# A change to a kernel

A Trainium2 kernel in raw Bass. Each change is traced through the code before it is run; then its result is given, and at the end why.

## The inputs

From the reference program:

~~~python
kernel_name = 'mk_early_fusion_d1_tok_img512_r4_c38b35'
~~~

The reference program's inputs, by name, type and shape:

~~~text
x: float32 [128, 3, 224, 224]
txt: float32 [128, 32, 128]
L0_tok_W: float32 [128, 2352]
L0_tok_b: float32 [128]
L0_tok_class_token: float32 [1, 128]
L0_tok_pos_embed: float32 [65, 128]
L0_attn_wq: complex64 [8, 16, 16]
L0_attn_wk: complex64 [8, 16, 16]
L0_attn_wv: complex64 [8, 16, 16]
L0_attn_w1: complex64 [128, 128]
L0_attn_w2: complex64 [128, 128]
L0_attn_gn_scale: float32 [128]
L0_attn_gn_bias: float32 [128]
L0_ffn_ln1_g: float32 [128]
L0_ffn_ln1_b: float32 [128]
L0_ffn_Wq: float32 [128, 128]
L0_ffn_bq: float32 [128]
L0_ffn_Wk: float32 [128, 128]
L0_ffn_bk: float32 [128]
L0_ffn_Wv: float32 [128, 128]
L0_ffn_bv: float32 [128]
L0_ffn_Wo: float32 [128, 128]
L0_ffn_bo: float32 [128]
L0_ffn_gate_W: float32 [128, 8]
L0_ffn_gate_b: float32 [8]
L0_ffn_W1: float32 [8, 128, 512]
L0_ffn_b1: float32 [8, 512]
L0_ffn_W2: float32 [8, 512, 128]
L0_ffn_b2: float32 [8, 128]
~~~

## The kernel

This version passes the check below. Parts that the changes do not touch are left out, as marked.

~~~python
from contextlib import ExitStack
import concourse.bass as bass
from concourse import mybir
import numpy as np
F32 = mybir.dt.float32
BF16 = mybir.dt.bfloat16
I32 = mybir.dt.int32
U32 = mybir.dt.uint32
ALU = mybir.AluOpType
ACT = mybir.ActivationFunctionType
AX = mybir.AxisListType
P = 128
B, CH, IMG, PATCH = 128, 3, 224, 28
NPATCH = (IMG // PATCH) ** 2
TXT = 32
S = 1 + NPATCH + TXT
H, DH = 8, 16
E, FF = 8, 512
G = 4
NG = B // G
N = G * S
NPG = G * NPATCH
IN_D = CH * PATCH * PATCH
KC = -(-IN_D // P)
KTAIL = IN_D - (KC - 1) * P
XP = [0, 6, 12, 18, KC]
FB = FF // P
HB = 48
ROW = 2 * P + 2
REG = B * S + P
SLOTS = 6
NT = -(-(B * S // P + E) // SLOTS) * SLOTS
PACK = FF + FB + P
NO_TOKEN = 1 << 20
EPS = 1e-5
def _pack(*fields):
    at, n = {}, 0
    for name, width in fields:
        at[name] = (n, width)
        n += width
    return at, n
CONST, CONST_W = _pack(
# ... lines 43 to 46 left out
WEIGHT, WEIGHT_W = _pack(
    ("wqr_t", P), ("wqi_t", P), ("wkr_t", P), ("wki_t", P), ("wvr_t", P), ("wvi_t", P),
    ("w1", P), ("w2", P), ("Wq", P), ("Wk", P), ("Wv", P), ("Wo_t", P), ("gate_W", E), ("gate_b", E))
COLUMN = ["tok_b", "cls", "gn_scale", "gn_bias", "ln1_g", "ln1_b", "bq", "bk", "bv", "bo"]
BANKS = {
# ... lines 52 to 58 left out
LAG = {"A": 0, "B": 1, "C": 2}
MIDDLE = [
# ... lines 61 to 65 left out
EARLY = 3
CHUNKS = {("A.scores", 0): (0, 1, 0, 1), ("A.scores", 1): (0, 1, 0, 1), ("A.scores", 2): (0, 1, 0, 1),
# ... lines 68 to 78 left out
BANK_OF = {use: bank for bank, uses in BANKS.items() for use in uses}
def fills(i, use):
    uses = BANKS[BANK_OF[use]]
    upto = uses[:uses.index(use) + 1]
    if not isinstance(i, int):
        return i * len(uses) + (len(upto) - sum(LAG[u[0]] for u in uses))
    before = sum(min(max(i - LAG[u[0]], 0), NG) for u in uses)
    return before + sum(0 <= i - LAG[u[0]] < NG for u in upto)
def later(i, stage):
    return not (isinstance(i, int) and i <= LAG[stage])
def fusion(nc, x_main, x_tail, w_main, w_tail, txt_t, pos_t, consts, weights, columns, token_no,
           exp_w1, exp_w2, no_token, out, rows, table):
    with ExitStack() as ctx:
        con = ctx.enter_context(nc.sbuf_tensor("con", [P, CONST_W], F32))
        w1e = ctx.enter_context(nc.sbuf_tensor("w1e", [P, E, PACK], F32))
        w2e = ctx.enter_context(nc.sbuf_tensor("w2e", [P, E, FB * P], F32))
        run = ctx.enter_context(nc.sbuf_tensor("run", [P, E], F32))
        blank = ctx.enter_context(nc.sbuf_tensor("blank", [P, ROW], F32))
        banks = {n: ctx.enter_context(nc.psum_tensor(f"bank_{n}", [P, 512], F32)) for n in BANKS}
        s_ew = ctx.enter_context(nc.semaphore("expert_weights_loaded"))
        s_scat = ctx.enter_context(nc.semaphore("rows_scattered"))
        s_blank = ctx.enter_context(nc.semaphore("blank_rows_written"))
        place_tokens(nc, banks, con, w1e, w2e, run, blank, s_ew, s_scat, s_blank,
                     x_main, x_tail, w_main, w_tail, txt_t, pos_t, consts, weights, columns, token_no,
                     exp_w1, exp_w2, no_token, rows)
        run_experts(nc, banks, con, w1e, w2e, run, blank, s_ew, s_scat, s_blank, rows, table, out)
def place_tokens(nc, banks, con, w1e, w2e, run, blank, s_ew, s_scat, s_blank,
                 x_main, x_tail, w_main, w_tail, txt_t, pos_t, consts, weights, columns, token_no,
                 exp_w1, exp_w2, no_token, rows):
    with ExitStack() as ctx:
        def sb(name, shape, dt=F32):
            return ctx.enter_context(nc.sbuf_tensor(name, shape, dt))
        def sem(name):
            return ctx.enter_context(nc.semaphore(name))
        def const(name, n=P):
            o, w = CONST[name]
            return con[0:n, o:o + w]
        def weight(name, n=P):
            o, w = WEIGHT[name]
            return wts[0:n, o:o + w]
        def column(name):
            k = COLUMN.index(name)
            return col[:, k:k + 1]
# ... lines 122 to 169 left out
        lidx = sb("lidx", [S, G, E])
        imin = sb("imin", [S, G])
        onehot = sb("onehot", [S, G + 1, E], BF16)
        place = sb("place", [S, G, E])
        placef = sb("placef", [S, G])
        placei = sb("placei", [S, G], I32)
        end_f = sb("end_f", [P, E])
        end_i = sb("end_i", [P, E], I32)
        filled = {n: sem(f"filled_{n}") for n in BANKS}
        drained = {n: sem(f"drained_{n}") for n in BANKS}
        s_x = [sem(f"x_loaded{k}") for k in range(4)]
        s_xused = [sem(f"x_used{k}") for k in range(4)]
        s_w, s_c, s_txt, s_blankin = sem("wtok_loaded"), sem("constants_loaded"), sem("txt_loaded"), sem("blank_loaded")
        s_neg, s_mm, s_made, s_zero = sem("neg_wqi_ready"), sem("weight_products"), sem("weights_made"), sem("vector_set_up")
        s_txtin = sem("txt_in_h0")
        s_sqa, s_lna = sem("squares_a"), sem("logs_a")
        s_eg, s_eg1, s_lng, s_sig = sem("exp_minus_g"), sem("one_plus_exp"), sem("log_one_plus_exp"), sem("sigmoid_ready")
        s_mixa, s_yn = sem("sequence_mixed"), sem("yn_ready")
        s_sqy, s_lny = sem("squares_y"), sem("logs_y")
        s_sqb, s_lnb = sem("squares_b"), sem("logs_b")
        s_sqc, s_lnc = sem("squares_c"), sem("logs_c")
        s_mx, s_prob, s_rden = sem("row_max_ready"), sem("prob_ready"), sem("reciprocal_sums")
        s_zn = sem("z2_normalised")
        s_th, s_route, s_onehot, s_gl, s_lexp = sem("th_ready"), sem("route_step"), sem("onehot_ready"), sem("logits_shifted"), sem("logits_exp")
        s_end = sem("end_rows")
        s_turn = sem("pool_turn")
        def use(pe, i, name):
            n = fills(i, name) - 1
            if not (isinstance(n, int) and n == 0):
                pe.wait_ge(drained[BANK_OF[name]], n)
            return banks[BANK_OF[name]]
        def full(eng, i, name):
            eng.wait_ge(filled[BANK_OF[name]], fills(i, name))
            return banks[BANK_OF[name]]
        def read(eng, i, name):
            eng.wait_ge(drained[BANK_OF[name]], fills(i, name))
        def done(ins, name):
            ins.then_inc(filled[BANK_OF[name]], 1)
        def drain(ins, name):
            ins.then_inc(drained[BANK_OF[name]], 1)
        def bodies(eng, body):
            body(0, True, False, False)
            body(1, True, True, False)
            body(2, True, True, True)
            with eng.Fori(3, NG - 1) as i:
                body(i, True, True, True)
            body(NG - 1, True, True, True)
            body(NG, False, True, True)
            body(NG + 1, False, False, True)
        block = ctx.enter_context(nc.Block())
        @block.sync
        def _(sp):
            sp.dma_start(con[:], consts).then_inc(s_c, 16)
            sp.dma_start(wts[:], weights).then_inc(s_c, 16)
            sp.dma_start(col[:], columns).then_inc(s_c, 16)
            sp.dma_start(pos[:], pos_t).then_inc(s_c, 16)
            sp.dma_start(tokno[:], token_no).then_inc(s_c, 16)
            sp.dma_start(wtok[:, 0:KC - 1, :], w_main).then_inc(s_w, 16)
            sp.dma_start(wtok[0:KTAIL, KC - 1, :], w_tail).then_inc(s_w, 16)
            def load_x(i, k):
                if k < 3:
                    src = x_main[bass.ds(i, 1), :, XP[k]:XP[k + 1], :].rearrange("g p c n -> (g p) c n")
                    dst = x_sb[:, XP[k]:XP[k + 1], :]
                else:
                    src = x_tail[bass.ds(i, 1), :, :].rearrange("g p n -> (g p) n")
                    dst = x_sb[0:KTAIL, KC - 1, :]
                sp.dma_start(dst, src).then_inc(s_x[k], 16)
            for k in range(4):
                load_x(0, k)
            def load_txt(i):
                sp.dma_start(txt[:], txt_t[bass.ds(i, 1), :, :, :].rearrange("n p g t -> (n p) g t")).then_inc(s_txt, 16)
            load_txt(0)
            sp.dma_start(blank[:], no_token).then_inc(s_blankin, 16)
            sp.wait_ge(s_blankin, 16)
            sp.dma_start(rows[E * REG:E * REG + P, :], blank[:]).then_inc(s_blankin, 16)
            def load_group(i):
                for k in range(4):
                    sp.wait_ge(s_xused[k], i)
                    load_x(i, k)
                sp.wait_ge(s_txtin, i)
                load_txt(i)
            load_group(1)
            sp.dma_start(w1e[:], exp_w1).then_inc(s_ew, 16)
            sp.dma_start(w2e[:], exp_w2).then_inc(s_ew, 16)
            with sp.Fori(2, NG) as i:
                load_group(i)
        @block.tensor
        def _(pe):
            def embed(i, c0, c1):
                if c0 == 0 and later(i, "A"):
                    pe.wait_ge(drained["emb"], i)
                for c in range(c0, c1):
                    if c in XP:
                        pe.wait_ge(s_x[XP.index(c)], (i + 1) * 16)
                    k = P if c < KC - 1 else KTAIL
                    mm = pe.matmul(banks["emb"][:, 0:NPG], wtok[0:k, c, :], x_sb[0:k, c, :],
                                   start=(c == 0), stop=(c == KC - 1))
                    if c + 1 in XP:
                        mm.then_inc(s_xused[XP.index(c + 1) - 1], 1)
            def product(i, name, lhs, rhs):
                ps = use(pe, i, name)
                done(pe.matmul(ps[:, 0:N], lhs, rhs, start=True, stop=True), name)
            pe.wait_ge(s_c, 80)
            pe.wait_ge(s_neg, 1)
            s0, s1, s2 = banks["s0"], banks["s1"], banks["s2"]
# ... lines 275 to 279 left out
            pe.matmul(s1[:, P:2 * P], weight("wvi_t"), const("minus_center_head"), start=True, stop=True)
            pe.matmul(s2[:, 0:P], weight("Wo_t"), const("center"), start=True, stop=True).then_inc(s_mm, 1)
            pe.wait_ge(s_made, 1)
            pe.matmul(s2[:, P:P + 1], woc[:], column("bv"), start=True, stop=False)
            pe.matmul(s2[:, P:P + 1], const("center"), column("bo"), start=False, stop=True).then_inc(s_mm, 1)
            pe.wait_ge(s_zero, 1)
            pe.wait_ge(s_w, 32)
            embed(0, 0, KC)
            def a_scores(i, k, fill):
                for g in range(4):
                    name = f"A.scores{k}.{g}"
                    ps = use(pe, i, name)
                    pair = slice(32 * g, 32 * g + 32)
                    t = slice(k * S, (k + 1) * S)
                    done(pe.matmul(ps[0:S, 0:4 * S], xn[pair, t], qm[pair, :, t], start=True, stop=True), name)
                    fill(CHUNKS["A.scores", k][g])
# ... lines 296 to 324 left out
            def b_probs_t(i, k, fill):
                for g in range(4):
                    name = f"B.probs_t{k}.{g}"
                    ps = use(pe, i, name)
                    pe.wait_ge(s_prob, (i - 1) * 8 + 4 * k + g + 1)
                    for j in range(4):
                        t = slice(j * S, (j + 1) * S)
                        mm = pe.transpose(ps[0:S, t], prob[:, k, g, t], const("ident")[0:S, 0:S])
                    done(mm, name)
                    fill(CHUNKS["B.probs_t", k][g])
# ... lines 335 to 359 left out
            def b_hrows(i, k, fill):
                ps = use(pe, i, "B.hrows")
                for c in range(4):
                    mm = pe.transpose(ps[0:S, c * P:(c + 1) * P], h1[:, c * S:(c + 1) * S], const("ident"))
                done(mm, "B.hrows")
# ... lines 365 to 374 left out
            def a_yvar(i, k, fill):
                pe.wait_ge(s_sqy, i + 1)
                product(i, "A.yvar", const("mean_head"), sqa[:])
            def a_out(i, k, fill):
                fill(KC)
                pe.wait_ge(s_yn, i + 1)
                product(i, "A.out", weight("w2"), yn[:])
            def b_wo(i, k, fill):
                read(pe, i, "B.o")
                product(i, "B.wo", woc[:], o2[:])
            def c_var2(i, k, fill):
                pe.wait_ge(s_sqc, i - 1)
                product(i, "C.var2", const("mean"), sqc[:])
            def b_v(i, k, fill):
                ps = use(pe, i, "B.v")
                for c in range(4):
                    mm = pe.matmul(ps[0:S, c * P:(c + 1) * P], x2[:, c * S:(c + 1) * S], weight("Wv"),
                                   start=True, stop=True)
                done(mm, "B.v")
            def a_gate(i, k, fill):
                product(i, "A.gate", weight("w1"), xn[:])
# ... lines 396 to 410 left out
            def body(i, a, b, c):
                ahead = [0]
                def fill(n):
                    if a and not (isinstance(i, int) and i == NG - 1):
                        embed(i + 1, ahead[0], min(ahead[0] + n, KC))
                        ahead[0] = min(ahead[0] + n, KC)
                if b:
                    read(pe, i - 1, "A.out")
                    product(i, "B.center", const("center"), h1[:])
                if a:
                    pe.wait_ge(drained["emb"], i + 1)
                    pe.wait_ge(s_txtin, i + 1)
                    product(i, "A.center", const("center"), h0[:].rearrange("p g s -> p (g s)"))
                if b:
                    pe.wait_ge(s_sqb, i)
                    product(i, "B.var", const("mean"), sqb[:])
                if a:
                    pe.wait_ge(s_sqa, i + 1)
                    product(i, "A.var", const("mean"), sqa[:])
                fill(EARLY)
                if b:
                    read(pe, i, "B.center")
                    product(i, "B.q", weight("Wq"), x2[:])
                    product(i, "B.k", weight("Wk"), x2[:])
                if a:
                    read(pe, i, "A.center")
                    product(i, "A.qr", ar[:], xn[:])
                    product(i, "A.qi", ai[:], xn[:])
                if a:
                    for half in range(2):
                        ps = use(pe, i, f"A.v{half}")
                        for k in range(2):
                            t = (2 * half + k) * S
                            mm = pe.matmul(ps[0:S, k * 2 * P:(k + 1) * 2 * P], xn[:, t:t + S], vc[:],
                                           start=True, stop=True)
                        done(mm, f"A.v{half}")
                if a:
                    read(pe, i, "A.qr")
                    read(pe, i, "A.qi")
                if b:
                    read(pe, i, "B.q")
                    read(pe, i, "B.k")
                for step, k in MIDDLE:
                    if {"A": a, "B": b, "C": c}[step[0]]:
                        steps[step](i, k, fill)
            bodies(pe, body)
        @block.scalar
        def _(act):
            act.preload_act_table_set("natural_log_exp_and_others")
            act.wait_ge(s_c, 80)
            act.mul(neg_wqi[:], weight("wqi_t"), -1.0).then_inc(s_neg, 1)
            act.mul(bq4[:], column("bq"), 0.25)
            act.mul(bko[:, 0:1], column("bk"), const("even"))
# ... lines 464 to 469 left out
            act.copy(vc[:], banks["s1"][:, 0:2 * P])
            act.copy(woc[:], banks["s2"][:, 0:P]).then_inc(s_made, 1)
            act.wait_ge(s_mm, 2)
            act.copy(bo2[:], banks["s2"][:, P:P + 1]).then_inc(s_made, 1)
            act.wait_ge(s_made, 2)
            act.wait_ge(s_zero, 1)
            def square(i, name, dst, s):
                ps = full(act, i, name)
                act.activation(dst, ps[:, 0:N], ACT.Square).then_inc(s, 1)
            def rstd(i, n, name, dst, s_ln):
                ps = full(act, i, name)
                act.activation(dst, ps[:, 0:N], ACT.Ln, bias=const("eps")).then_inc(s_ln, 1)
                act.wait_ge(s_ln, n)
                drain(act.activation(dst, dst, ACT.Exp, scale=-0.5), name)
            def values(i, name, dst):
                ps = full(act, i, name)
                drain(act.copy(dst, ps[0:S, 0:512].rearrange("p (q e) -> p q e", e=DH)), name)
            def body(i, a, b, c):
# ... lines 488 to 509 left out
                for step, k in MIDDLE:
# ... lines 511 to 539 left out
                    if step == "B.hrows" and b:
                        if c:
                            act.wait_ge(s_scat, 16 * G * (i - 1))
                        ps = full(act, i, "B.hrows")
                        drain(act.copy(row_sb[:, :, P:2 * P], ps[0:S, 0:512].rearrange("p (c w) -> p c w", c=G)),
# ... lines 545 to 557 left out
        def _(dve):
            dve.memset(vp[:], 0.0)
            dve.memset(vp2[:], 0.0)
            dve.memset(onehot[:], 0.0)
            dve.wait_ge(s_c, 80)
            dve.tensor_scalar(h0[:, :, 0], pos[:, 0:1].to_broadcast([P, G]), column("cls"), None, ALU.mult)
            dve.tensor_copy(run[:], const("run0")).then_inc(s_zero, 1)
            dve.wait_ge(s_zero, 1)
            dve.wait_ge(s_made, 2)
            def tokens(i):
                dve.wait_ge(s_xused[3], i + 1)
                drain(dve.scalar_tensor_tensor(
                    out=h0[:, :, 1:1 + NPATCH],
                    in0=banks["emb"][:, 0:NPG].rearrange("p (g n) -> p g n", g=G), scalar=column("tok_b"),
                    in1=pos[:, 1:1 + NPATCH].unsqueeze(1).to_broadcast([P, G, NPATCH]),
                    op0=ALU.add, op1=ALU.mult), "A.tokens")
            def body(i, a, b, c):
# ... lines 575 to 592 left out
                for step, k in MIDDLE:
                    if step == "B.v" and c:
                        read(dve, i, "C.var2")
                        dve.scalar_tensor_tensor(out=z2[:], in0=z2[:], scalar=column("ln1_g"), in1=rsc[:],
                                                 op0=ALU.mult, op1=ALU.mult).then_inc(s_zn, 1)
                        dve.wait_ge(s_zn, i - 1)
                        dve.tensor_scalar(th[:], z2[:], column("ln1_b"), None, ALU.add).then_inc(s_th, 1)
                    if step == "A.gate" and a:
                        dve.wait_ge(s_eg, i + 1)
                        dve.tensor_scalar(sig[:], sig[:], 1e19, 1.0, ALU.min, ALU.add).then_inc(s_eg1, 1)
                    if step == "A.scores" and a:
                        if k >= 2:
# ... lines 605 to 619 left out
                    if step == "B.scores" and b:
                        for g in range(4):
                            name = f"B.scores{k}.{g}"
                            ps = full(dve, i, name)[0:S, 0:4 * S].rearrange("p (j t) -> p j t", j=4)
                            mg = mx[:, 4 * k + g, :]
                            dve.tensor_reduce(mg, ps, AX.X, ALU.max).then_inc(s_mx, 1)
                            dve.wait_ge(s_mx, m * 8 + 4 * k + g + 1)
                            drain(dve.tensor_tensor(
                                prob[:, k, g, :].rearrange("p (j t) -> p j t", j=4), ps,
                                mg.unsqueeze(2).to_broadcast([S, 4, S]), ALU.subtract), name)
                    if step == "A.mix" and k == 1 and c:
                        choose(i)
                    if step == "C.rank" and c:
                        place_rows(i)
                    if step == "A.yvar" and a:
                        read(dve, i, "A.yvar")
                        drain(dve.scalar_tensor_tensor(out=yn[:], in0=banks["x"][:, 0:N], scalar=column("gn_scale"),
                                                       in1=rsa[:], op0=ALU.mult, op1=ALU.mult), "A.y")
                        read(dve, i, "A.y")
                        dve.scalar_tensor_tensor(out=yn[:], in0=yn[:], scalar=column("gn_bias"), in1=gate[:],
                                                 op0=ALU.add, op1=ALU.mult).then_inc(s_yn, 1)
                    if step == "B.mix" and k == 1 and b:
                        dve.wait_ge(s_rden, i)
                        ps = full(dve, i, "B.o")
# ... lines 644 to 653 left out
                    if step == "B.wo" and b:
                        ps = full(dve, i, "B.wo")
                        drain(dve.scalar_tensor_tensor(out=z2[:], in0=ps[:, 0:N], scalar=bo2[:], in1=x2[:],
                                                       op0=ALU.add, op1=ALU.add), "B.wo")
            def step(m, ins, k):
                ins.then_inc(s_route, 1)
                dve.wait_ge(s_route, m * 9 + k)
            def over(ap):
                return ap.unsqueeze(2).to_broadcast([S, G, E])
            def by_expert(ap):
                return ap.rearrange("p (g e) -> p g e", g=G)
            def choose(i):
                m = i - 2
                ps = full(dve, i, "C.logits")
                drain(dve.tensor_tensor(lg[:], by_expert(ps[0:S, 0:G * E]),
                                        weight("gate_b", S).unsqueeze(1).to_broadcast([S, G, E]), ALU.add), "C.logits")
                read(dve, i, "C.logits")
                step(m, dve.tensor_reduce(lmax[:], lg[:], AX.X, ALU.max), 1)
                dve.tensor_tensor(lg[:], lg[:], over(lmax[:]), ALU.subtract).then_inc(s_gl, 1)
                dve.wait_ge(s_gl, m + 1)
                step(m, dve.tensor_scalar(lidx[:], lg[:], 0.0, -float(E), ALU.is_equal, ALU.mult), 2)
                step(m, dve.tensor_tensor(lidx[:], lidx[:], by_expert(const("expert8", S)), ALU.add), 3)
                step(m, dve.tensor_reduce(imin[:], lidx[:], AX.X, ALU.min), 4)
                dve.tensor_tensor(onehot[:, 0:G, :], by_expert(const("expert", S)), over(imin[:]),
                                  ALU.is_equal).then_inc(s_onehot, 1)
            def place_rows(i):
                m = i - 2
                if later(i, "C"):
                    dve.wait_ge(s_scat, 16 * G * m)
                dve.tensor_copy(row_sb[:].bitcast(I32)[:, :, 2 * P + 1], tokno[0:S, bass.ds(m * G, G)])
                dve.wait_ge(s_lexp, m + 1)
                step(m, dve.tensor_reduce(lsum[:], lexp[:], AX.X, ALU.add), 5)
                dve.reciprocal(row_sb[:, :, 2 * P], lsum[:])
                ps = full(dve, i, "C.rank")
                dve.wait_ge(s_onehot, m + 1)
                step(m, dve.tensor_tensor(place[:], by_expert(ps[0:S, 0:G * E]),
                                          run[0:S, :].unsqueeze(1).to_broadcast([S, G, E]), ALU.add), 6)
                drain(dve.tensor_tensor(run[:], run[:], ps[:, G * E:(G + 1) * E], ALU.add), "C.rank")
                step(m, dve.tensor_tensor(place[:], place[:], onehot[:, 0:G, :], ALU.mult), 7)
                step(m, dve.tensor_reduce(placef[:], place[:], AX.X, ALU.add), 8)
                step(m, dve.tensor_copy(placei[:], placef[:]), 9)
            tokens(0)
            bodies(dve, body)
            read(dve, NG + 1, "C.rank")
            dve.tensor_scalar(end_f[:], run[:], const("row"), None, ALU.add).then_inc(s_end, 1)
            dve.wait_ge(s_end, 1)
            dve.tensor_copy(end_i[:], end_f[:]).then_inc(s_end, 1)
        @block.gpsimd
        def _(pool):
            def text(i):
                pool.wait_ge(s_txt, (i + 1) * 16)
                pool.sem_inc(s_turn, 1)
                pool.tensor_copy(h0[:, :, 1 + NPATCH:S], txt[:]).then_inc(s_txtin, 1)
            def body(i, a, b, c):
                if c:
                    m = i - 2
                    pool.wait_ge(s_route, m * 9 + 9)
                    pool.sem_inc(s_turn, 1)
                    read(pool, i, "C.trows")
                    pool.sem_inc(s_turn, 1)
                    read(pool, i - 1, "B.hrows")
                    pool.sem_inc(s_turn, 1)
                    for c in range(G):
                        pool.indirect_dma_start(
                            out=rows[:, :], out_offset=bass.IndirectOffsetOnAxis(ap=placei[:, c:c + 1], axis=0),
                            in_=row_sb[:, c, :], in_offset=None).then_inc(s_scat, 16)
                if a and not (isinstance(i, int) and i == NG - 1):
                    read(pool, i, "A.out")
                    pool.sem_inc(s_turn, 1)
                    text(i + 1)
            text(0)
            bodies(pool, body)
            pool.wait_ge(s_end, 2)
            pool.wait_ge(s_blankin, 16)
            for e in range(E):
                pool.indirect_dma_start(
                    out=rows[:, :], out_offset=bass.IndirectOffsetOnAxis(ap=end_i[:, e:e + 1], axis=0),
                    in_=blank[:], in_offset=None).then_inc(s_blank, 16)
            pool.wait_ge(s_blankin, 32)
            pool.wait_ge(s_blank, 16 * E)
            pool.wait_ge(s_scat, 16 * B)
            pool.wait_ge(s_ew, 32)
def run_experts(nc, banks, con, w1e, w2e, run, blank, s_ew, s_scat, s_blank, rows, table, out):
    with ExitStack() as ctx:
        def sb(name, shape, dt=F32):
            return ctx.enter_context(nc.sbuf_tensor(name, shape, dt))
        def sem(name):
            return ctx.enter_context(nc.semaphore(name))
        def const(name, n=P):
            o, w = CONST[name]
            return con[0:n, o:o + w]
        cnt_f = sb("cnt_f", [P, E])
        cnt_i = sb("cnt_i", [P, E], I32)
        tiles = sb("tiles", [P, E])
        last = sb("last", [P, E])
        from_ = sb("from_", [P, E])
        past = sb("past", [P, E])
        mine = sb("mine", [P, E])
        first_row = sb("first_row", [P, E])
        tcol = sb("tcol", [P, 4])
        tab_i = sb("tab_i", [P, 2], I32)
        tab = sb("tab", [1, NT + SLOTS, 2], I32)
        row = sb("row", [P, SLOTS, ROW])
        w1b = sb("w1b", [P, SLOTS, PACK])
        t_t = sb("t_t", [P, SLOTS, P])
        hid = sb("hid", [P, SLOTS, FB, P])
        y = sb("y", [P, SLOTS, P])
        yo = sb("yo", [P, SLOTS, P])
        tok = sb("tok", [P, SLOTS, 1], I32)
        s_tab, s_tabd, s_tabin = sem("table_step"), sem("table_in_dram"), sem("table_loaded")
        s_row = [sem(f"rows_loaded{s}") for s in range(SLOTS)]
        s_tp, s_in = sem("tile_transposed"), sem("t_t_and_weights_ready")
        s_m1, s_gelu = sem("hidden_product"), sem("hidden_ready")
        s_m2, s_y, s_yo = sem("output_product"), sem("y_biased"), sem("yo_ready")
        s_out = [sem(f"out_written{s}") for s in range(SLOTS)]
        s_turn = sem("pool_turn2")
        bank_t, bank_h, bank_o = ("z", "w"), ("x", "y"), ("s0", "s1")
        LAST = NT // SLOTS - 1
        block = ctx.enter_context(nc.Block())
        @block.sync
        def _(sp):
            sp.wait_ge(s_tab, 13)
            sp.dma_start(table, tab_i[0:NT, :]).then_inc(s_tabd, 16)
            sp.wait_ge(s_tabd, 16)
            sp.dma_start(tab[:, 0:NT, :], table.rearrange("(o j) w -> o j w", o=1)).then_inc(s_tabin, 16)
            sp.wait_ge(s_tabin, 16)
            def load(n, s):
                if later(n, "A"):
                    sp.wait_ge(s_yo, SLOTS * n + s + 1 - SLOTS)
                first = sp.value_load(tab[0:1, bass.ds(SLOTS * n + s, 1), 0], min_val=0, max_val=E * REG)
                sp.dma_start(row[:, s, :], rows[bass.ds(first, P), :]).then_inc(s_row[s], 16)
            for s in range(SLOTS):
                load(0, s)
            with sp.Fori(1, LAST + 1) as n:
                for s in range(SLOTS):
                    load(n, s)
            for s in range(SLOTS):
                sp.wait_ge(s_out[s], 16 * (LAST + 1))
        def steps(eng, step, ahead):
            def four(n, last=False):
                for s in range(SLOTS):
                    step(n, s, [not last or s + k < SLOTS for k in range(ahead + 1)])
            four(0)
            four(1)
            with eng.Fori(2, LAST) as n:
                four(n)
            four(LAST, True)
        def after(n, s, k):
            return n + (s + k) // SLOTS, (s + k) % SLOTS
        @block.tensor
        def _(pe):
            pe.wait_ge(s_tabin, 16)
            def tile_t(n, s):
                pe.wait_ge(s_row[s], 16 * (n + 1))
                pe.transpose(banks[bank_t[s % 2]][:, 0:P], row[:, s, 0:P], const("ident")).then_inc(s_tp, 1)
            def hidden(n, s):
                j = SLOTS * n + s
                pe.wait_ge(s_in, 2 * (j + 1))
                for f in range(FB):
                    mm = pe.matmul(banks[bank_h[s % 2]][:, f * P:(f + 1) * P], w1b[:, s, f * P:(f + 1) * P],
                                   t_t[:, s, :], start=True, stop=True)
                mm.then_inc(s_m1, 1)
            def output(n, s, e):
                j = SLOTS * n + s
                if not (isinstance(n, int) and n == 0 and s < 2):
                    pe.wait_ge(s_y, j - 1)
                w = w2e[:, bass.ds(e, 1), :].rearrange("p o f -> p (o f)")
                for f in range(FB):
                    pe.wait_ge(s_gelu, FB * j + f + 1)
                    mm = pe.matmul(banks[bank_o[s % 2]][:, 0:P], hid[:, s, f, :], w[:, f * P:(f + 1) * P],
                                   start=(f == 0), stop=(f == FB - 1))
                mm.then_inc(s_m2, 1)
            def step(n, s, more):
                e = pe.value_load(tab[0:1, bass.ds(SLOTS * n + s, 1), 1], min_val=0, max_val=E - 1)
                if more[2]:
                    tile_t(*after(n, s, 2))
                if more[1]:
                    hidden(*after(n, s, 1))
                output(n, s, e)
            tile_t(0, 0)
            tile_t(0, 1)
            hidden(0, 0)
            steps(pe, step, 2)
        @block.scalar
        def _(act):
            act.preload_act_table(ACT.Gelu_apprx_tanh)
            def step(n, s, more):
                act.wait_ge(s_m1, SLOTS * n + s + 1)
                for f in range(FB):
                    act.activation(hid[:, s, f, :], banks[bank_h[s % 2]][:, f * P:(f + 1) * P], ACT.Gelu_apprx_tanh,
                                   bias=w1b[:, s, FF + f:FF + f + 1]).then_inc(s_gelu, 1)
            steps(act, step, 0)
        @block.vector
        def _(dve):
            count = [0]
            def step(ins):
                count[0] += 1
                ins.then_inc(s_tab, 1)
                dve.wait_ge(s_tab, count[0])
            step(dve.tensor_tensor(cnt_f[:], run[:], const("run0"), ALU.subtract))
            step(dve.tensor_scalar(cnt_i[:], cnt_f[:], float(P - 1), None, ALU.add))
            step(dve.tensor_scalar(cnt_i[:], cnt_i[:], 7, None, ALU.arith_shift_right))
            step(dve.tensor_copy(tiles[:], cnt_i[:]))
            step(dve.tensor_tensor_scan(last[:], const("ones")[:, 0:E], tiles[:], 0.0, ALU.mult, ALU.add))
            step(dve.tensor_tensor(from_[:], last[:], tiles[:], ALU.subtract))
            step(dve.tensor_scalar(past[:], last[:], const("row"), None, ALU.is_le))
            dve.tensor_reduce(tcol[:, 0:1], past[:], AX.X, ALU.add)
            step(dve.tensor_scalar(mine[:], from_[:], const("row"), None, ALU.is_le))
            dve.tensor_tensor(mine[:], mine[:], past[:], ALU.subtract)
            dve.tensor_scalar(from_[:], from_[:], const("row"), -float(P), ALU.subtract, ALU.mult)
            step(dve.tensor_scalar(tcol[:, 2:3], tcol[:, 0:1], float(E), float(E * REG), ALU.is_equal, ALU.mult))
            step(dve.tensor_tensor(first_row[:], from_[:], const("run0"), ALU.add))
            step(dve.tensor_tensor(first_row[:], first_row[:], mine[:], ALU.mult))
            step(dve.tensor_reduce(tcol[:, 1:2], first_row[:], AX.X, ALU.add))
            dve.tensor_scalar(tab_i[:, 1:2], tcol[:, 0:1], float(E - 1), None, ALU.min)
            step(dve.tensor_tensor(tab_i[:, 0:1], tcol[:, 1:2], tcol[:, 2:3], ALU.add))
            assert count[0] == 13
            dve.wait_ge(s_tabin, 16)
            def tile_in(n, s):
                e = dve.value_load(tab[0:1, bass.ds(SLOTS * n + s, 1), 1], min_val=0, max_val=E - 1)
                dve.wait_ge(s_tp, SLOTS * n + s + 1)
                dve.tensor_copy(t_t[:, s, :], banks[bank_t[s % 2]][:, 0:P]).then_inc(s_in, 1)
                dve.tensor_copy(w1b[:, s, :],
                                w1e[:, bass.ds(e, 1), :].rearrange("p o f -> p (o f)")).then_inc(s_in, 1)
            def result(n, s):
                j = SLOTS * n + s
                dve.wait_ge(s_m2, j + 1)
                dve.tensor_tensor(y[:, s, :], banks[bank_o[s % 2]][:, 0:P], w1b[:, s, FF + FB:], ALU.add).then_inc(s_y, 1)
                if later(n, "A"):
                    dve.wait_ge(s_out[s], 16 * n)
                dve.wait_ge(s_row[s], 16 * (n + 1))
                dve.tensor_copy(tok[:, s, :], row[:, s, 2 * P + 1:2 * P + 2].bitcast(I32))
                dve.wait_ge(s_y, j + 1)
                dve.scalar_tensor_tensor(out=yo[:, s, :], in0=y[:, s, :], scalar=row[:, s, 2 * P:2 * P + 1],
                                         in1=row[:, s, P:2 * P], op0=ALU.mult, op1=ALU.add).then_inc(s_yo, 1)
            def step(n, s, more):
                if more[2]:
                    tile_in(*after(n, s, 2))
                if s or not isinstance(n, int) or n:
                    result(*after(n, s, -1))
            tile_in(0, 0)
            tile_in(0, 1)
            steps(dve, step, 2)
            result(LAST, SLOTS - 1)
        @block.gpsimd
        def _(pool):
            with pool.Fori(0, LAST + 1) as n:
                for s in range(SLOTS):
                    pool.wait_ge(s_yo, SLOTS * n + s + 1)
                    pool.sem_inc(s_turn, 1)
                    pool.indirect_dma_start(out=out, out_offset=bass.IndirectOffsetOnAxis(ap=tok[:, s, :], axis=0),
                                            in_=yo[:, s, :], in_offset=None, bounds_check=B * S - 1,
                                            oob_is_err=False).then_inc(s_out[s], 16)
def kernel(x, txt, L0_tok_W, L0_tok_b, L0_tok_class_token, L0_tok_pos_embed, L0_attn_wq, L0_attn_wk, L0_attn_wv,
# ... lines 908 to 924 left out
    def put(name, a):
        o, w = CONST[name]
        c[:a.shape[0], o:o + w] = a
# ... lines 928 to 949 left out
    put("eps", np.full((P, 1), EPS))
    put("expert", np.tile(np.arange(E), (P, G)))
    put("expert8", np.tile(np.arange(E) + E, (P, G)))
    put("run0", np.tile(np.arange(E) * REG, (P, 1)))
    put("row", np.arange(P)[:, None])
    token_no = (np.minimum(np.arange(P), S - 1)[:, None] + np.arange(B)[None, :] * S).astype(np.int32)
    blank = np.zeros((P, ROW), f)
    blank.view(np.int32)[:, 2 * P + 1] = NO_TOKEN
    w = np.zeros((P, WEIGHT_W), f)
    def lay(name, a):
        o, n = WEIGHT[name]
        w[:, o:o + n] = a
    def plane(a, k):
        a = np.ascontiguousarray(a)
        return a.view(f).reshape(a.shape + (2,))[..., k]
# ... lines 965 to 979 left out
        L0_ffn_bq, L0_ffn_bk, L0_ffn_bv, L0_ffn_bo)], axis=1))
    exp_w1 = np.zeros((P, E, PACK), f)
# ... lines 982 to 984 left out
    exp_w2 = np.ascontiguousarray(np.asarray(L0_ffn_W2).reshape(E, FB, P, P).transpose(2, 0, 1, 3).reshape(P, E, FF))
    nc = _bacc.Bacc("TRN2", target_bir_lowering=False, num_devices=1)
    arrays, args = {}, []
    for name, a in (("x_main", x_main), ("x_tail", x_tail), ("w_main", w_main), ("w_tail", w_tail), ("txt_t", txt_t),
                    ("pos_t", pos_t), ("consts", c), ("weights", w), ("columns", columns), ("token_no", token_no),
                    ("exp_w1", exp_w1), ("exp_w2", exp_w2), ("no_token", blank)):
        arrays[f"in_{name}"] = a
        args.append(nc.dram_tensor(f"in_{name}", a.shape, mybir.dt.from_np(a.dtype), kind="ExternalInput").ap())
    out = nc.dram_tensor("out_tokens", (B * S, P), F32, kind="ExternalOutput").ap()
    rows = nc.dram_tensor("expert_rows", (E * REG + P, ROW), F32, kind="Internal").ap()
    table = nc.dram_tensor("tile_table", (NT, 2), I32, kind="Internal").ap()
    fusion(nc, *args, out, rows, table)
    r = _run(nc, [arrays], core_ids=[0])
    return r.results[0]["out_tokens"].reshape(B, S, P)
~~~

## The check

Each version is built for the chip and then run in the instruction-level simulator with its race detector on. The run must end, and the outputs must be finite and agree with the reference within bounds. A version can fail by a data race, a semaphore race, a deadlock, NaN or inf, wrong values, a read of memory that it has not written, or a refusal by the build. The simulator fills memory that was never written with NaN and refuses most reads of bytes that still belong to an earlier tile.

## Change 1, to the kernel above

~~~diff
--- before.py
+++ after.py
@@ -28,8 +28,9 @@
 HB = 48
 ROW = 2 * P + 2
 REG = B * S + P
-SLOTS = 6
-NT = -(-(B * S // P + E) // SLOTS) * SLOTS
+SLOTS = 8
+NT = -(-((B * S + E * (P - 1)) // P) // SLOTS) * SLOTS
+LEFT = G * S + P
 PACK = FF + FB + P
 NO_TOKEN = 1 << 20
 EPS = 1e-5
@@ -87,22 +88,22 @@
 def later(i, stage):
     return not (isinstance(i, int) and i <= LAG[stage])
 def fusion(nc, x_main, x_tail, w_main, w_tail, txt_t, pos_t, consts, weights, columns, token_no,
-           exp_w1, exp_w2, no_token, out, rows, table):
+           exp_w1, exp_w2, no_token, out, rows):
     with ExitStack() as ctx:
         con = ctx.enter_context(nc.sbuf_tensor("con", [P, CONST_W], F32))
         w1e = ctx.enter_context(nc.sbuf_tensor("w1e", [P, E, PACK], F32))
         w2e = ctx.enter_context(nc.sbuf_tensor("w2e", [P, E, FB * P], F32))
         run = ctx.enter_context(nc.sbuf_tensor("run", [P, E], F32))
-        blank = ctx.enter_context(nc.sbuf_tensor("blank", [P, ROW], F32))
+        tab = ctx.enter_context(nc.sbuf_tensor("tab", [P, 2, NT], I32))
         banks = {n: ctx.enter_context(nc.psum_tensor(f"bank_{n}", [P, 512], F32)) for n in BANKS}
         s_ew = ctx.enter_context(nc.semaphore("expert_weights_loaded"))
         s_scat = ctx.enter_context(nc.semaphore("rows_scattered"))
         s_blank = ctx.enter_context(nc.semaphore("blank_rows_written"))
-        place_tokens(nc, banks, con, w1e, w2e, run, blank, s_ew, s_scat, s_blank,
+        place_tokens(nc, banks, con, w1e, w2e, run, tab, s_ew, s_scat, s_blank,
                      x_main, x_tail, w_main, w_tail, txt_t, pos_t, consts, weights, columns, token_no,
                      exp_w1, exp_w2, no_token, rows)
-        run_experts(nc, banks, con, w1e, w2e, run, blank, s_ew, s_scat, s_blank, rows, table, out)
-def place_tokens(nc, banks, con, w1e, w2e, run, blank, s_ew, s_scat, s_blank,
+        run_experts(nc, banks, con, w1e, w2e, tab, rows, out)
+def place_tokens(nc, banks, con, w1e, w2e, run, tab, s_ew, s_scat, s_blank,
                  x_main, x_tail, w_main, w_tail, txt_t, pos_t, consts, weights, columns, token_no,
                  exp_w1, exp_w2, no_token, rows):
     with ExitStack() as ctx:
@@ -173,13 +174,22 @@
         place = sb("place", [S, G, E])
         placef = sb("placef", [S, G])
         placei = sb("placei", [S, G], I32)
-        end_f = sb("end_f", [P, E])
-        end_i = sb("end_i", [P, E], I32)
+        run_i = sb("run_i", [P, E], I32)
+        cnt_f = sb("cnt_f", [P, E])
+        cnt_i = sb("cnt_i", [P, E], I32)
+        tiles = sb("tiles", [P, E])
+        last = sb("last", [P, E])
+        from_ = sb("from_", [P, E])
+        past = sb("past", [P, E])
+        mine = sb("mine", [P, E])
+        first_row = sb("first_row", [P, E])
+        tcol = sb("tcol", [P, 4])
+        spread = sb("spread", [P, 2, NT])
         filled = {n: sem(f"filled_{n}") for n in BANKS}
         drained = {n: sem(f"drained_{n}") for n in BANKS}
         s_x = [sem(f"x_loaded{k}") for k in range(4)]
         s_xused = [sem(f"x_used{k}") for k in range(4)]
-        s_w, s_c, s_txt, s_blankin = sem("wtok_loaded"), sem("constants_loaded"), sem("txt_loaded"), sem("blank_loaded")
+        s_w, s_c, s_txt = sem("wtok_loaded"), sem("constants_loaded"), sem("txt_loaded")
         s_neg, s_mm, s_made, s_zero = sem("neg_wqi_ready"), sem("weight_products"), sem("weights_made"), sem("vector_set_up")
         s_txtin = sem("txt_in_h0")
         s_sqa, s_lna = sem("squares_a"), sem("logs_a")
@@ -191,7 +201,8 @@
         s_mx, s_prob, s_rden = sem("row_max_ready"), sem("prob_ready"), sem("reciprocal_sums")
         s_zn = sem("z2_normalised")
         s_th, s_route, s_onehot, s_gl, s_lexp = sem("th_ready"), sem("route_step"), sem("onehot_ready"), sem("logits_shifted"), sem("logits_exp")
-        s_end = sem("end_rows")
+        s_run = sem("run_before_the_last_group")
+        s_tab, s_spread, s_tabm = sem("table_step"), sem("table_spread"), sem("table_product")
         s_turn = sem("pool_turn")
         def use(pe, i, name):
             n = fills(i, name) - 1
@@ -239,9 +250,6 @@
             def load_txt(i):
                 sp.dma_start(txt[:], txt_t[bass.ds(i, 1), :, :, :].rearrange("n p g t -> (n p) g t")).then_inc(s_txt, 16)
             load_txt(0)
-            sp.dma_start(blank[:], no_token).then_inc(s_blankin, 16)
-            sp.wait_ge(s_blankin, 16)
-            sp.dma_start(rows[E * REG:E * REG + P, :], blank[:]).then_inc(s_blankin, 16)
             def load_group(i):
                 for k in range(4):
                     sp.wait_ge(s_xused[k], i)
@@ -253,6 +261,11 @@
             sp.dma_start(w2e[:], exp_w2).then_inc(s_ew, 16)
             with sp.Fori(2, NG) as i:
                 load_group(i)
+            sp.dma_start(rows[E * REG:E * REG + P, :], no_token[0:P, :]).then_inc(s_blank, 16)
+            sp.wait_ge(s_run, 1)
+            for e in range(E):
+                first = sp.value_load(run_i[0:1, e:e + 1], min_val=e * REG, max_val=e * REG + (NG - 1) * G * S)
+                sp.dma_start(rows[bass.ds(first, LEFT), :], no_token).then_inc(s_blank, 16)
         @block.tensor
         def _(pe):
             def embed(i, c0, c1):
@@ -454,6 +467,10 @@
                     if {"A": a, "B": b, "C": c}[step[0]]:
                         steps[step](i, k, fill)
             bodies(pe, body)
+            pe.wait_ge(s_spread, 1)
+            read(pe, NG, BANKS["s0"][-1])
+            pe.matmul(banks["s0"][:, 0:2 * NT], const("ones"), spread[:].rearrange("p k j -> p (k j)"),
+                      start=True, stop=True).then_inc(s_tabm, 1)
         @block.scalar
         def _(act):
             act.preload_act_table_set("natural_log_exp_and_others")
@@ -631,6 +648,9 @@
                         choose(i)
                     if step == "C.rank" and c:
                         place_rows(i)
+                        if isinstance(i, int) and i == NG:
+                            read(dve, i, "C.rank")
+                            dve.tensor_copy(run_i[:], run[:]).then_inc(s_run, 1)
                     if step == "A.yvar" and a:
                         read(dve, i, "A.yvar")
                         drain(dve.scalar_tensor_tensor(out=yn[:], in0=banks["x"][:, 0:N], scalar=column("gn_scale"),
@@ -694,10 +714,32 @@
                 step(m, dve.tensor_copy(placei[:], placef[:]), 9)
             tokens(0)
             bodies(dve, body)
+            count = [0]
+            def made(ins):
+                count[0] += 1
+                ins.then_inc(s_tab, 1)
+                dve.wait_ge(s_tab, count[0])
             read(dve, NG + 1, "C.rank")
-            dve.tensor_scalar(end_f[:], run[:], const("row"), None, ALU.add).then_inc(s_end, 1)
-            dve.wait_ge(s_end, 1)
-            dve.tensor_copy(end_i[:], end_f[:]).then_inc(s_end, 1)
+            made(dve.tensor_tensor(cnt_f[:], run[:], const("run0"), ALU.subtract))
+            made(dve.tensor_scalar(cnt_i[:], cnt_f[:], float(P - 1), None, ALU.add))
+            made(dve.tensor_scalar(cnt_i[:], cnt_i[:], 7, None, ALU.arith_shift_right))
+            made(dve.tensor_copy(tiles[:], cnt_i[:]))
+            made(dve.tensor_tensor_scan(last[:], const("ones")[:, 0:E], tiles[:], 0.0, ALU.mult, ALU.add))
+            made(dve.tensor_tensor(from_[:], last[:], tiles[:], ALU.subtract))
+            made(dve.tensor_scalar(past[:], last[:], const("row"), None, ALU.is_le))
+            dve.tensor_reduce(tcol[:, 0:1], past[:], AX.X, ALU.add)
+            made(dve.tensor_scalar(mine[:], from_[:], const("row"), None, ALU.is_le))
+            dve.tensor_tensor(mine[:], mine[:], past[:], ALU.subtract)
+            dve.tensor_scalar(from_[:], from_[:], const("row"), -float(P), ALU.subtract, ALU.mult)
+            made(dve.tensor_scalar(tcol[:, 2:3], tcol[:, 0:1], float(E), float(E * REG), ALU.is_equal, ALU.mult))
+            made(dve.tensor_tensor(first_row[:], from_[:], const("run0"), ALU.add))
+            made(dve.tensor_tensor(first_row[:], first_row[:], mine[:], ALU.mult))
+            dve.tensor_scalar(tcol[:, 3:4], tcol[:, 0:1], float(E - 1), None, ALU.min)
+            made(dve.tensor_reduce(tcol[:, 1:2], first_row[:], AX.X, ALU.add))
+            dve.tensor_scalar(spread[:, 0, :], const("ident")[:, 0:NT], tcol[:, 1:2], tcol[:, 2:3], ALU.mult, ALU.bypass)
+            dve.tensor_scalar(spread[:, 1, :], const("ident")[:, 0:NT], tcol[:, 3:4], None, ALU.mult).then_inc(s_spread, 1)
+            dve.wait_ge(s_tabm, 1)
+            dve.tensor_copy(tab[:], banks["s0"][:, 0:2 * NT].rearrange("p (k j) -> p k j", k=2))
         @block.gpsimd
         def _(pool):
             def text(i):
@@ -707,6 +749,9 @@
             def body(i, a, b, c):
                 if c:
                     m = i - 2
+                    if isinstance(i, int) and i == NG + 1:
+                        pool.wait_ge(s_blank, 16 * (E + 1))
+                        pool.sem_inc(s_turn, 1)
                     pool.wait_ge(s_route, m * 9 + 9)
                     pool.sem_inc(s_turn, 1)
                     read(pool, i, "C.trows")
@@ -723,17 +768,9 @@
                     text(i + 1)
             text(0)
             bodies(pool, body)
-            pool.wait_ge(s_end, 2)
-            pool.wait_ge(s_blankin, 16)
-            for e in range(E):
-                pool.indirect_dma_start(
-                    out=rows[:, :], out_offset=bass.IndirectOffsetOnAxis(ap=end_i[:, e:e + 1], axis=0),
-                    in_=blank[:], in_offset=None).then_inc(s_blank, 16)
-            pool.wait_ge(s_blankin, 32)
-            pool.wait_ge(s_blank, 16 * E)
             pool.wait_ge(s_scat, 16 * B)
             pool.wait_ge(s_ew, 32)
-def run_experts(nc, banks, con, w1e, w2e, run, blank, s_ew, s_scat, s_blank, rows, table, out):
+def run_experts(nc, banks, con, w1e, w2e, tab, rows, out):
     with ExitStack() as ctx:
         def sb(name, shape, dt=F32):
             return ctx.enter_context(nc.sbuf_tensor(name, shape, dt))
@@ -742,17 +779,6 @@
         def const(name, n=P):
             o, w = CONST[name]
             return con[0:n, o:o + w]
-        cnt_f = sb("cnt_f", [P, E])
-        cnt_i = sb("cnt_i", [P, E], I32)
-        tiles = sb("tiles", [P, E])
-        last = sb("last", [P, E])
-        from_ = sb("from_", [P, E])
-        past = sb("past", [P, E])
-        mine = sb("mine", [P, E])
-        first_row = sb("first_row", [P, E])
-        tcol = sb("tcol", [P, 4])
-        tab_i = sb("tab_i", [P, 2], I32)
-        tab = sb("tab", [1, NT + SLOTS, 2], I32)
         row = sb("row", [P, SLOTS, ROW])
         w1b = sb("w1b", [P, SLOTS, PACK])
         t_t = sb("t_t", [P, SLOTS, P])
@@ -760,7 +786,6 @@
         y = sb("y", [P, SLOTS, P])
         yo = sb("yo", [P, SLOTS, P])
         tok = sb("tok", [P, SLOTS, 1], I32)
-        s_tab, s_tabd, s_tabin = sem("table_step"), sem("table_in_dram"), sem("table_loaded")
         s_row = [sem(f"rows_loaded{s}") for s in range(SLOTS)]
         s_tp, s_in = sem("tile_transposed"), sem("t_t_and_weights_ready")
         s_m1, s_gelu = sem("hidden_product"), sem("hidden_ready")
@@ -772,15 +797,10 @@
         block = ctx.enter_context(nc.Block())
         @block.sync
         def _(sp):
-            sp.wait_ge(s_tab, 13)
-            sp.dma_start(table, tab_i[0:NT, :]).then_inc(s_tabd, 16)
-            sp.wait_ge(s_tabd, 16)
-            sp.dma_start(tab[:, 0:NT, :], table.rearrange("(o j) w -> o j w", o=1)).then_inc(s_tabin, 16)
-            sp.wait_ge(s_tabin, 16)
             def load(n, s):
                 if later(n, "A"):
                     sp.wait_ge(s_yo, SLOTS * n + s + 1 - SLOTS)
-                first = sp.value_load(tab[0:1, bass.ds(SLOTS * n + s, 1), 0], min_val=0, max_val=E * REG)
+                first = sp.value_load(tab[0:1, 0, bass.ds(SLOTS * n + s, 1)], min_val=0, max_val=E * REG)
                 sp.dma_start(row[:, s, :], rows[bass.ds(first, P), :]).then_inc(s_row[s], 16)
             for s in range(SLOTS):
                 load(0, s)
@@ -802,7 +822,6 @@
             return n + (s + k) // SLOTS, (s + k) % SLOTS
         @block.tensor
         def _(pe):
-            pe.wait_ge(s_tabin, 16)
             def tile_t(n, s):
                 pe.wait_ge(s_row[s], 16 * (n + 1))
                 pe.transpose(banks[bank_t[s % 2]][:, 0:P], row[:, s, 0:P], const("ident")).then_inc(s_tp, 1)
@@ -824,7 +843,7 @@
                                    start=(f == 0), stop=(f == FB - 1))
                 mm.then_inc(s_m2, 1)
             def step(n, s, more):
-                e = pe.value_load(tab[0:1, bass.ds(SLOTS * n + s, 1), 1], min_val=0, max_val=E - 1)
+                e = pe.value_load(tab[0:1, 1, bass.ds(SLOTS * n + s, 1)], min_val=0, max_val=E - 1)
                 if more[2]:
                     tile_t(*after(n, s, 2))
                 if more[1]:
@@ -845,32 +864,8 @@
             steps(act, step, 0)
         @block.vector
         def _(dve):
-            count = [0]
-            def step(ins):
-                count[0] += 1
-                ins.then_inc(s_tab, 1)
-                dve.wait_ge(s_tab, count[0])
-            step(dve.tensor_tensor(cnt_f[:], run[:], const("run0"), ALU.subtract))
-            step(dve.tensor_scalar(cnt_i[:], cnt_f[:], float(P - 1), None, ALU.add))
-            step(dve.tensor_scalar(cnt_i[:], cnt_i[:], 7, None, ALU.arith_shift_right))
-            step(dve.tensor_copy(tiles[:], cnt_i[:]))
-            step(dve.tensor_tensor_scan(last[:], const("ones")[:, 0:E], tiles[:], 0.0, ALU.mult, ALU.add))
-            step(dve.tensor_tensor(from_[:], last[:], tiles[:], ALU.subtract))
-            step(dve.tensor_scalar(past[:], last[:], const("row"), None, ALU.is_le))
-            dve.tensor_reduce(tcol[:, 0:1], past[:], AX.X, ALU.add)
-            step(dve.tensor_scalar(mine[:], from_[:], const("row"), None, ALU.is_le))
-            dve.tensor_tensor(mine[:], mine[:], past[:], ALU.subtract)
-            dve.tensor_scalar(from_[:], from_[:], const("row"), -float(P), ALU.subtract, ALU.mult)
-            step(dve.tensor_scalar(tcol[:, 2:3], tcol[:, 0:1], float(E), float(E * REG), ALU.is_equal, ALU.mult))
-            step(dve.tensor_tensor(first_row[:], from_[:], const("run0"), ALU.add))
-            step(dve.tensor_tensor(first_row[:], first_row[:], mine[:], ALU.mult))
-            step(dve.tensor_reduce(tcol[:, 1:2], first_row[:], AX.X, ALU.add))
-            dve.tensor_scalar(tab_i[:, 1:2], tcol[:, 0:1], float(E - 1), None, ALU.min)
-            step(dve.tensor_tensor(tab_i[:, 0:1], tcol[:, 1:2], tcol[:, 2:3], ALU.add))
-            assert count[0] == 13
-            dve.wait_ge(s_tabin, 16)
             def tile_in(n, s):
-                e = dve.value_load(tab[0:1, bass.ds(SLOTS * n + s, 1), 1], min_val=0, max_val=E - 1)
+                e = dve.value_load(tab[0:1, 1, bass.ds(SLOTS * n + s, 1)], min_val=0, max_val=E - 1)
                 dve.wait_ge(s_tp, SLOTS * n + s + 1)
                 dve.tensor_copy(t_t[:, s, :], banks[bank_t[s % 2]][:, 0:P]).then_inc(s_in, 1)
                 dve.tensor_copy(w1b[:, s, :],
@@ -953,7 +948,7 @@
     put("run0", np.tile(np.arange(E) * REG, (P, 1)))
     put("row", np.arange(P)[:, None])
     token_no = (np.minimum(np.arange(P), S - 1)[:, None] + np.arange(B)[None, :] * S).astype(np.int32)
-    blank = np.zeros((P, ROW), f)
+    blank = np.zeros((LEFT, ROW), f)
     blank.view(np.int32)[:, 2 * P + 1] = NO_TOKEN
     w = np.zeros((P, WEIGHT_W), f)
     def lay(name, a):
@@ -992,7 +987,6 @@
         args.append(nc.dram_tensor(f"in_{name}", a.shape, mybir.dt.from_np(a.dtype), kind="ExternalInput").ap())
     out = nc.dram_tensor("out_tokens", (B * S, P), F32, kind="ExternalOutput").ap()
     rows = nc.dram_tensor("expert_rows", (E * REG + P, ROW), F32, kind="Internal").ap()
-    table = nc.dram_tensor("tile_table", (NT, 2), I32, kind="Internal").ap()
-    fusion(nc, *args, out, rows, table)
+    fusion(nc, *args, out, rows)
     r = _run(nc, [arrays], core_ids=[0])
     return r.results[0]["out_tokens"].reshape(B, S, P)
~~~

### Trace

1. The hunks in order.
- Constants: `SLOTS` 6→8, new `NT` formula, `LEFT = G * S + P`.
- `fusion`: `table` and `blank` go; `tab` [P, 2, NT] int32 becomes shared by both phases.
- `place_tokens` buffers: `end_f`/`end_i` go; `run_i`, table temporaries, `tcol` and `spread` [P, 2, NT] come in.
- Semaphores: `s_blankin`, `s_end` go; `s_run`, `s_tab`, `s_spread`, `s_tabm` come in.
- SP: the early blank load and store go; nine DRAM-to-DRAM writes of `no_token` into `rows` come after the loads.
- PE: one matmul into bank `s0`, columns 0:2*NT.
- DVE: `run_i` copy at `i == NG`; table arithmetic moved here; `spread`, then `tab` copied from PSUM.
- Pool: wait on `s_blank` before the last group's scatter; final blank scatters go.
- `run_experts`: table steps and the DRAM round trip go; indices become `tab[0:1, 0/1, ...]`.
- Host: `blank` has LEFT rows; the `table` tensor goes.

2. Sizes. S = 1+64+32 = 97, G = 4, NG = 32, B*S = 12416 = 97*128, REG = 12544. Old NT = ceil(105/6)*6 = 108. New NT: (12416 + 8*127)//128 = 13432//128 = 104, already 13*8. The sum of ceil(c_e/128) over eight experts is at most 104, so live tiles fit. `LAST` = 12, and the trips 0, 1, Fori(2,12), 12 cover 13 trips of eight. 2*NT = 208 fp32 columns fit one 512-column bank. `ident[:, 0:104]` lies inside 128 columns.

3. Space. The slot buffers of the second phase are row 8256, w1b 20608, t_t 4096, hid 16384, y 4096, yo 4096, tok 32: 57568 bytes. The visible residents are w1e 20608, w2e 16384, run 32, tab 832. `con` is not fully visible, but it would have to be enormous to reach the limit. First-phase growth is below 2 KiB. No space fault follows.

4. Do the blank rows cover what is read? At `i == NG`, m = 30, and `read(dve, i, "C.rank")` waits for the `run` update before `run_i` is copied. So `run_i` holds the end after groups 0..30. SP writes 516 rows from there. The last group adds at most 388 rows and tile rounding at most 127 more: 515 rows. The maximum start, e*12544 + 31*388 = e*12544 + 12028, plus 516 equals (e+1)*12544 exactly, so region e+1 is untouched. The last expert stops before `E * REG`, whose 128 rows have their own write. Coverage is complete.

5. Could a blank write land over a real row? Groups up to 30 scatter below `run_i`, disjoint from the blank. Group 31 is scattered at `i == NG + 1`, after `pool.wait_ge(s_blank, 16 * (E + 1))` = 144. Increments are 16 for the trash rows plus 8*16 = 144, so only completion of all nine meets it. The Trainium skill states that the full increment means landed data. Closed.

6. Is there a cycle? SP needs `s_run`, given by DVE in body 32. That body needs `s_scat` 16*4*30, given by pool body 31. Pool waits for `s_blank` only in body 33. No cycle. `run` is overwritten in body 33 by the same engine long after the `run_i` copy, with `s_route` steps between. `s_scat` totals 2048 = 16*B, as its final wait asks.

7. Who writes `tab` before its readers? DVE copies PSUM into `tab` as the last DVE instruction of the first block, without an increment. The readers are in the second block, so the block boundary must order them; the waits removed with the table (`s_tabin`) have that as their only replacement. The printed lines do not show the boundary's exact content, and no failure can be concluded from it.

8. The PE matmul. `const("ones")` must be 128 wide; its declaration is left out. `run[:]` is updated from 128 partitions of a rank product, which is consistent with that width. The bank wait is `read(pe, NG, BANKS["s0"][-1])`; the bank list is left out, so whether a stage C use is last there cannot be settled. `s_spread` is raised only after `read(dve, NG + 1, "C.rank")`. PE fp32 holds values up to 100352 with a 0/1 partner, and each column of `spread` has one nonzero row. So `tab[k][j]` is `spread[j, k, j]`, on every partition.

9. Table arithmetic. The `made` calls number 12, and the old code had 13. Which was lost? The missing one is `tensor_tensor(tab_i[:, 0:1], tcol[:, 1:2], tcol[:, 2:3], ALU.add)`. Is its addition made elsewhere? The replacement is `dve.tensor_scalar(spread[:, 0, :], const("ident")[:, 0:NT], tcol[:, 1:2], tcol[:, 2:3], ALU.mult, ALU.bypass)`. The first op gives ident * tcol1; the second is a bypass, which passes that on, leaving tcol2 unused. `tcol[:, 2:3]` is the `E * REG` = 100352 offset for tiles after the last live one.

10. Follow a dead tile j, j >= the total of tiles. All eight `past` are 1, so tcol0 = 8. All `from_ <= j` are 1, so `mine` = 1-1 = 0, and `first_row` and tcol1 are 0. tcol3 = min(8, 7) = 7. So `tab` gives first = 0, expert 7. For a live tile tcol2 = 0, so live tiles stay right.

11. How many dead tiles are there? Total = (12416 + padding)/128. For 104 the padding must be 896 of at most 1016 rows; ordinary counts pad about half, giving about 101. So roughly three tiles are dead. SP then loads `rows[0:128]`, which holds expert 0's first real tokens with real token numbers. The hidden product uses expert 7's weights. Pool scatters to `out` by `tok`, within `B * S - 1`, so `bounds_check` does not drop it. The correct result from tile 0 was written on trip 0, and DVE's `s_out[0]` wait on trip 1 orders it earlier. The later write wins: up to 128 tokens carry expert 7's FFN output, all finite.

12. Two dead tiles in neighbouring slots, such as 102 and 103, scatter identical out rows under `s_out[6]` and `s_out[7]`, with no wait between them for the first one's completion. The Trainium skill states that DMAs are unordered even on one queue. That is a formal write-write overlap, though both write the same values. Whether the detector follows indirect target addresses is not shown; the four unordered scatters over `rows[:, :]` in the passing code show that it does not take the whole tensor.

13. Weighing. Blank coverage, tile count and waits close. The dropped `E * REG` is certain whenever a dead tile exists and expert 0 holds tokens, on every schedule. The overlap among dead tiles is a second possible report. The forecast is wrong values, with a data race next.

Verdict before the run: it gives wrong values (chance of passing: 6 in 100).

### Result

The version failed with a data race.

~~~text
RaceCondition: Single-core race (core 0)
WRITE(out_tokens) without proper synchronization with prior op WRITE(out_tokens) that updates out_written6 to 208, but this WRITE only waited on out_written6 >= 192. Both are SDMA packets (numbered per (queue, engine) ring, over the whole run, in the order their producers registered them): prior is packet #230 on SWDGE queue 0 (qPoolDynamic) engine 0; current is packet #231 on SWDGE queue 0 (qPoolDynamic) engine 0: same ring (engine 0), but no packet from #230 up to (not including) #231 carries DMB or WB, and a bit on the later packet itself orders nothing before it. Remedy: DMB or WB on the e [cut]
Prior Instruction I-6785 :  PL DMACopy out=[dt.float32@out_tokens_set:[[128, 12416], [1, 128]]] in=[dt.float32@yo_set+768:[[1024, 128], [1, 128]], dt.int32@tok_set+6:[[8, 128], [1, 1]], R[Pool_val_12415_6783]] queue=qPoolDynamic mode=Copy oob_is_err=False cce_op=AluOpType.bypass single_packet=False ant_dge_precooked=False  update:S[out_written6]+=16
Current Instruction I-6792 :  PL DMACopy out=[dt.float32@out_tokens_set:[[128, 12416], [1, 128]]] in=[dt.float32@yo_set+896:[[1024, 128], [1, 128]], dt.int32@tok_set+7:[[8, 128], [1, 1]], R[Pool_val_12415_6790]] queue=qPoolDynamic mode=Copy oob_is_err=False cce_op=AluOpType.bypass single_packet=False ant_dge_precooked=False  update:S[out_written7]+=16
~~~

## Trying a fix

Steps 9 to 12 found it: out_written6 and out_written7 on the last trip (208 = 16*13) are tiles 102 and 103, dead, sharing `out` targets because `ALU.bypass` drops `E * REG`. The sum is needed before the diagonal spread; an add as second op would fill whole rows.

~~~diff
--- before.py
+++ after.py
@@ -737,5 +737,6 @@
             dve.tensor_scalar(tcol[:, 3:4], tcol[:, 0:1], float(E - 1), None, ALU.min)
             made(dve.tensor_reduce(tcol[:, 1:2], first_row[:], AX.X, ALU.add))
-            dve.tensor_scalar(spread[:, 0, :], const("ident")[:, 0:NT], tcol[:, 1:2], tcol[:, 2:3], ALU.mult, ALU.bypass)
+            made(dve.tensor_tensor(tcol[:, 1:2], tcol[:, 1:2], tcol[:, 2:3], ALU.add))
+            dve.tensor_scalar(spread[:, 0, :], const("ident")[:, 0:NT], tcol[:, 1:2], None, ALU.mult)
             dve.tensor_scalar(spread[:, 1, :], const("ident")[:, 0:NT], tcol[:, 3:4], None, ALU.mult).then_inc(s_spread, 1)
             dve.wait_ge(s_tabm, 1)
~~~

Dead tiles get first = 100352, inside the limit of `value_load`, and read the rows SP filled with `NO_TOKEN`; their scatters then fall outside `bounds_check`. Live tiles add zero. The added step waits on `s_tab` for 13 before `spread` is made, and no buffer grows. The run had already reached the last slot of the last trip, so little is left unseen except the output comparison and the exactness of the fp32 product. A pass is likely. Chance of passing: 90 in 100.

The patched version passed the check.

The pass confirms that the start of a dead tile was the fault, and that no second one stood behind it in the simulator; the patched version was not run on a chip. The patch cures it: the two scatters stay unordered but no longer name a row of `out`. It costs one more waited DVE step, and the on-chip table, the eight slots and the early blank rows stay. No other printed line lost its addend.

## Why change 1 failed

Two indirect scatters with no wait, drain or barrier between them are safe only while no row of the destination is written by both. The rule comes from the Trainium skill's DMA page: neither a shared queue nor a shared engine orders one DMA's write before a later one's. Before the change the dead tiles started at `E * REG`, loaded `NO_TOKEN`, above `bounds_check=B * S - 1`, and named no row.

A chip would be harmed, by the code (not run): the racing writes carry equal data, but both overwrite tile 0's tokens with results from expert 7's weights.

The trace in hindsight. Steps 9 to 11 reached the lost addition, and step 12 named the pair of tiles. Step 12 went wrong in its weight: "Whether the detector follows indirect target addresses is not shown". Its own argument applies to `out` as well: the passing loop scatters different slots with no wait between them for the earlier one's completion, and only distinct tokens, with the bounds check dropping `NO_TOKEN` rows, keep those writes apart. A checker that accepts this has to compare the addressed rows, so equal rows are reported.

Step 13 then ranked wrong values first. They follow from any dead tile while expert 0 holds tokens, but outputs are compared only after the run, and the race stops it.

Step 11's "roughly three" dead tiles was an estimate. Two are likely: with tile 101 dead as well, the pair 101 and 102 would have clashed earlier. The patched version has neither the overlap nor the wrong rows. The counts of steps 2 to 6 stand on recount.

To carry over. When a change rewrites the arithmetic behind indirect scatter indices, check where padding tiles now point: two unordered scatters that were safe only because their rows differed, or because the bounds check dropped them, become a race once they write the same rows, and the race report comes before any comparison of values.
